# A change to a kernel

A Trainium2 kernel in Tile for eight cores. Each change is traced through the code before it is run; then its result is given, and at the end why.

## The kernel

This version passes the check below. Parts that the changes do not touch are left out, as marked.

~~~python
import concourse.bass as bass
import concourse.tile as tile
from concourse import mybir
from concourse.masks import make_identity
DT = mybir.dt
BF = DT.bfloat16
F32 = DT.float32
AF = mybir.ActivationFunctionType
ALU = mybir.AluOpType
AX = mybir.AxisListType
GROUPS = [list(range(8))]
NT = 2304
HS = 31
RT = 62
NTL = 38
NPAD = RT * NTL
NKP = 4
NQ = 5
PIECES = [(0, 2016), (2016, 2304)]
def input_shard_spec():
    ax = ("core_a", "core_b", "hbm")
    return {
        "L0_conv_mask": (ax, None, None),
        "L0_conv_Wq": (None, ax),
        "L0_conv_Wk": (None, ax),
        "L0_conv_bq": (ax,),
        "L0_conv_bk": (ax,),
        "L0_conv_Wv": (None, ax),
        "L0_conv_bv": (ax,),
        "L0_conv_dw_w": (None, None, None, ax),
        "L0_conv_dw_b": (ax,),
    }
def kernel(tc, ins, outs):
    nc = tc.nc
    pid = nc.partition_id()
    half = pid % 2
    bo = pid // 2
    x = ins["x"]
    xf = x[:, :, :, :].rearrange("b h w c -> (b h w) c")
    outf = outs[0][:, :, :, :].rearrange("b h w c -> (b h w) c")
    const = tc.sbuf_pool(name="const", bufs=1)
    cp = const.__enter__()
    dram = tc.tile_pool(name="dram", bufs=1, space=bass.MemoryType.DRAM)
    dp = dram.__enter__()
    def cct(shape, dtype, name):
        return cp.tile(shape, dtype, name=name)
    ident = cct([128, 128], BF, "ident")
    make_identity(nc, ident[:])
    identf = cct([128, 128], F32, "identf")
    nc.gpsimd.tensor_copy(identf[:], ident[:])
    ones = cct([128, 128], BF, "ones")
    nc.gpsimd.memset(ones[:], 1.0)
    onesf = cct([128, 128], F32, "onesf")
# ... lines 54 to 59 stand in the diff
    C = cct([128, NT], BF, "c")
    QX1 = cct([128, 2, NPAD], BF, "qx1")
    dm = cct([128, 2, 32], BF, "dm")
    Osb = cct([128, NPAD], BF, "osb")
    LPo = cct([128, NT], BF, "LPo")
    OT = cct([128, NT], BF, "OT")
    LT = cct([8, NT], BF, "LT")
    sendP = dp.tile([8, 16, NT], BF, name="sendP")
    sendO = [dp.tile([8, 16, n1 - n0], BF, name=f"sendO{j}") for j, (n0, n1) in enumerate(PIECES)]
    sendL = [dp.tile([8, n1 - n0], BF, name=f"sendL{j}") for j, (n0, n1) in enumerate(PIECES)]
    mask = ins["L0_conv_mask"]
    def load_kp(t):
        for h in range(2):
            m0 = t * RT + HS * h
            r = min(HS, NT - m0)
            if r > 0:
                for p in range(2):
# ... lines 77 to 104 stand in the diff
        def rot4(dst, src, eng):
            for s, f in ((0, 1.0), (1, 0.25)):
                eng.tensor_scalar_mul(dst[:, 0, s, :], src[:, s, :], f)
                d2 = dst[:, 1, s, :].rearrange("p (i two) -> p i two", two=2)
                s2 = src[:, s, :].rearrange("p (i two) -> p i two", two=2)
# ... lines 110 to 118 stand in the diff
        nc.vector.tensor_copy(BR[:, 3], brow[:, 3:4, :].to_broadcast([1, 8, 16]))
        bps = ps.tile([128, 4], F32, name="bps", tag="small")
        for k in range(4):
            nc.tensor.matmul(bps[:, k:k + 1], lhsT=BR[:, k].rearrange("p a b -> p (a b)"), rhs=ones[0:1, 0:1], start=True, stop=True)
# ... lines 123 to 159 stand in the diff
        ga = pp.tile([128, 2, 4], F32, name="ga")
        nc.vector.tensor_copy(ga[:].rearrange("p a b -> p (a b)"), gps[:])
        vr = pp.tile([128, 4], F32, name="vr")
# ... lines 163 to 261 stand in the diff
                    for s in range(2):
                        nc.sync.dma_start(out=sendP[2 * b + s, :, c * 1152:(c + 1) * 1152], in_=LPs[64 * c + 16 * b:64 * c + 16 * b + 16, :])
            with tc.collective(replica_groups=GROUPS, shared_outs=[LPo[:]], sems=1) as cc:
                (recv,) = cc.sems
                n = cc.remote_dma_broadcast_einops(LPo[:], sendP[:], remote_sem=recv, rearrange="R S c n -> S (R c) n")
                cc.wait_inc(recv, n, acquire=[LPo[:]])
        out.append(send)
        return out
    def exchange(j):
        n0, n1 = PIECES[j]
        for b in range(4):
            for s in range(2):
                nc.sync.dma_start(out=sendO[j][2 * b + s], in_=Osb[32 * b:32 * b + 16, n0:n1])
                nc.sync.dma_start(out=sendL[j][2 * b + s:2 * b + s + 1, :], in_=Osb[32 * b + 16:32 * b + 17, n0:n1])
        with tc.collective(replica_groups=GROUPS, shared_outs=[OT[:, n0:n1], LT[:, n0:n1]], sems=1) as cc:
            (recv,) = cc.sems
            n = cc.remote_dma_broadcast_einops(OT[:, n0:n1], sendO[j][:], remote_sem=recv, rearrange="R S c n -> S (R c) n")
            n += cc.remote_dma_broadcast_einops(LT[:, n0:n1], sendL[j][:], remote_sem=recv, rearrange="R S n -> S R n")
# ... lines 280 to 286 stand in the diff
        def build_q(t):
            nc.gpsimd.tensor_mul(Q[t % NQ][:], QX1[:, :, t * RT:t * RT + 32].unsqueeze(2).to_broadcast([128, 2, 2, 32]),
                                 dm[:].unsqueeze(1).to_broadcast([128, 2, 2, 32]))
        def s1_item(t, c):
            w = 512 if c < 4 else 256
            ns = nset(t)
            if c == 0:
                MX[t] = mp.tile([128, 2, 5], F32, name="mx")
            a = s1p.tile([128, 2, 512], F32, name="s1")
            for h in range(ns):
                for p in range(2):
                    nc.tensor.matmul(a[64 * p:64 * p + 64, h, 0:w], lhsT=Q[t % NQ][64 * h:64 * h + 64, p].rearrange("k b n -> k (b n)"),
                                     rhs=KP[t % NKP][64 * h:64 * h + 64, p, c * 512:c * 512 + w], start=True, stop=True)
            nc.vector.reduce_max(MX[t][:, 0:ns, c], a[:, 0:ns, 0:w], axis=AX.X)
            if c == 4:
                MR[t] = mp.tile([128, 2], BF, name="m2")
# ... lines 303 to 309 stand in the diff
            for h in range(ns):
                nc.sync.dma_start(out=Q[t % NQ][64 * h + 32:64 * h + 33].rearrange("o p b n -> o (p b n)"), in_=mr[h:h + 1, :])
        def st_item(t, k):
            ns = nset(t)
            if k == 0:
                P_[t] = ptp.tile([128, 2, 18, 4, 32], BF, name="P")
            nm = 4 if k < 4 else 2
            aa = [stp.tile([128, 4, 4, 32], F32, name="st") for _ in range(ns)]
            for j in range(nm):
                i = 4 * k + j
                for p in range(2):
                    for h in range(ns):
                        for u in range(2):
                            nc.tensor.matmul(aa[h][64 * u:64 * u + 64, j, 2 * p:2 * p + 2], lhsT=KP[t % NKP][64 * h:64 * h + 64, p, i * 128 + 64 * u:i * 128 + 64 * u + 64],
                                             rhs=Q[t % NQ][64 * h:64 * h + 64, p], start=True, stop=True)
            for h in range(ns):
# ... lines 326 to 363 stand in the diff
    def ct(shape, dtype, name):
        return lp_.tile(shape, dtype, name=name)
    XR = ct([128, 18, 128], F32, "xr")
    wo = ct([128, 128], BF, "wo")
    nc.gpsimd.dma_start(out=wo[:], in_=ins["L0_conv_Wo"][:, :])
    bor = ct([1, 128], BF, "bor")
    nc.gpsimd.dma_start(out=bor[:], in_=ins["L0_conv_bo"][:].unsqueeze(0))
    with tc.sbuf_pool(name="xrp", bufs=1) as pp, tc.psum_pool(name="xrps", bufs=2) as ps:
        xo = pp.tile([128, 18, 128], BF, name="xo")
        nc.gpsimd.dma_start(out=xo[:], in_=xf[bass.ds(bo * NT, NT), :].rearrange("(i p) c -> p i c", p=128))
        for g in range(6):
            pj = ps.tile([128, 3, 128], F32, name="pj4", tag="pj")
            for i in range(3):
                k = g * 3 + i
                nc.tensor.matmul(pj[:, i, :], lhsT=LPo[:, k * 128:(k + 1) * 128], rhs=wo[:], start=True, stop=False)
                nc.tensor.matmul(pj[:, i, :], lhsT=ones[0:1, :], rhs=bor[:], start=False, stop=False)
                nc.tensor.matmul(pj[:, i, :], lhsT=ident[:], rhs=xo[:, k, :], start=False, stop=True)
            nc.scalar.copy(XR[:, g * 3:(g + 1) * 3, :], pj[:])
    E8 = ct([8, 8, 16], BF, "E8")
    nc.gpsimd.tensor_copy(E8[:], ident[0:8, 0:8].unsqueeze(2).to_broadcast([8, 8, 16]))
    T = ct([128, 18, 128], F32, "T")
    tn = ct([128, 18, 128], BF, "tn")
    tnT = ct([128, NT], BF, "tnT")
    VB = ct([128, 18, 130], BF, "VB")
    QP = ct([128, 1152], BF, "QP")
    T2o = ct([128, 9, 128], F32, "T2o")
    def small_ln(pool, src, ntile, out_fn, eps, name):
        mvv = pool.tile([128, ntile, 2], F32, name=name + "mv")
        for i in range(ntile):
            stt = pool.tile([128, 6], F32, name=name + "st", tag=name + "st", bufs=4)
            nc.vector.bn_stats(stt[:], src[:, i, :])
            nc.vector.bn_aggr(mvv[:, i, :], stt[:])
        r = pool.tile([128, ntile], F32, name=name + "r")
        nc.scalar.activation(r[:], mvv[:, :, 1], AF.Ln, bias=eps[:])
        nc.scalar.activation(r[:], r[:], AF.Exp, scale=-0.5)
        nm = pool.tile([128, ntile], F32, name=name + "nm")
        nc.vector.tensor_mul(nm[:], mvv[:, :, 0], r[:])
        nc.vector.tensor_scalar_mul(nm[:], nm[:], -1.0)
        for i in range(ntile):
            out_fn(i, nm[:, i:i + 1], r[:, i:i + 1])
    with tc.sbuf_pool(name="p2", bufs=1) as pp, tc.psum_pool(name="p2ps", bufs=2) as ps:
        wqk = pp.tile([128, 3, 128], BF, name="wqk")
        nc.gpsimd.dma_start(out=wqk[:, 0, :], in_=ins["L1_attn_Wq"][:, :])
        nc.gpsimd.dma_start(out=wqk[:, 1, :], in_=ins["L1_attn_Wk"][:, :])
        nc.gpsimd.dma_start(out=wqk[:, 2, :], in_=ins["L1_attn_Wv"][:, :])
        brw = pp.tile([1, 2, 128], BF, name="brw")
        nc.gpsimd.dma_start(out=brw[:, 0, :], in_=ins["L1_attn_bq"][:].unsqueeze(0))
        nc.gpsimd.dma_start(out=brw[:, 1, :], in_=ins["L1_attn_bv"][:].unsqueeze(0))
        wT = pp.tile([128, 2, 128], BF, name="wT")
        tp = ps.tile([128, 2, 128], BF, name="tpw", tag="tp")
        for k in range(2):
            nc.tensor.transpose(tp[:, k, :], wqk[:, k, :], ident[:])
        nc.vector.tensor_copy(wT[:], tp[:])
        gp = ps.tile([128, 128], F32, name="gp", tag="mm")
        nc.tensor.matmul(gp[:], lhsT=wT[:, 0, :], rhs=wT[:, 1, :], start=True, stop=True)
        G = pp.tile([128, 128], BF, name="G")
        nc.vector.tensor_copy(G[:], gp[:])
        bq = pp.tile([128, 1], BF, name="bq")
        bp = ps.tile([128, 1], F32, name="bp", tag="mm")
        nc.tensor.matmul(bp[:], lhsT=brw[:, 0, :], rhs=ones[0:1, 0:1], start=True, stop=True)
        nc.vector.tensor_copy(bq[:], bp[:])
        bp2 = ps.tile([128, 1], F32, name="bp2", tag="mm")
        nc.tensor.matmul(bp2[:], lhsT=wT[:, 1, :], rhs=bq[:], start=True, stop=True)
        gcol = pp.tile([128, 1], F32, name="gcol")
        nc.vector.tensor_copy(gcol[:], bp2[:])
        bvp = ps.tile([128, 128], F32, name="bvp", tag="mm")
        nc.tensor.matmul(bvp[:], lhsT=ones[0:1, :], rhs=brw[:, 1, :], start=True, stop=True)
        bvb = pp.tile([128, 128], F32, name="bvb")
        nc.vector.tensor_copy(bvb[:], bvp[:])
        RL = pp.tile([8, NT], F32, name="RL")
        RB = pp.tile([8, NT], BF, name="RB")
        AT = pp.tile([128, NT], BF, name="AT")
        for g in range(6):
            sl = slice(g * 384, (g + 1) * 384)
            nc.scalar.activation(RL[:, sl], LT[:, sl], AF.Ln)
            nc.scalar.activation(RB[:, sl], RL[:, sl], AF.Exp, scale=-1.0)
            bc = ps.tile([128, 384], F32, name="bc", tag="mm")
            nc.tensor.matmul(bc[:], lhsT=E8[:].rearrange("p a b -> p (a b)"), rhs=RB[:, sl], start=True, stop=True)
            nc.vector.tensor_tensor(AT[:, sl], OT[:, sl], bc[:], ALU.mult)
            tt = ps.tile([128, 3, 128], F32, name="tt", tag="tt")
# ... lines 444 to 447 left out
        def ln1(i, nm, r):
            if i % 2 == 0:
                nc.scalar.activation(tn[:, i, :], T[:, i, :], AF.Identity, bias=nm, scale=r)
            else:
                nc.vector.tensor_scalar(tn[:, i, :], T[:, i, :], r, nm, ALU.mult, ALU.add)
        small_ln(pp, T, 18, ln1, eps5, "l1")
        for g in range(3):
            tp = ps.tile([128, 6, 128], BF, name="tp2", tag="tp")
            for i in range(6):
                nc.tensor.transpose(tp[:, i, :], tn[:, g * 6 + i, :], ident[:])
            nc.scalar.copy(tnT[:, g * 768:(g + 1) * 768], tp[:].rearrange("p a b -> p (a b)"))
        tnO = pp.tile([128, 1152], BF, name="tnO")
        nc.vector.tensor_copy(tnO[:], tnT[:, bass.ds(half * 1152, 1152)])
        for g in range(3):
            qp_ = ps.tile([128, 384], F32, name="qp", tag="mm")
# ... lines 463 to 465 left out
        for g in range(6):
            vp = ps.tile([128, 3, 128], F32, name="vp", tag="tt")
# ... lines 468 to 470 left out
            nc.scalar.copy(VB[:, g * 3:(g + 1) * 3, 0:128], vp[:])
        nc.gpsimd.tensor_add(T2o[:], T[:, bass.ds(half * 9, 9), :], bvb[:].unsqueeze(1).to_broadcast([128, 9, 128]))
    with tc.sbuf_pool(name="p3", bufs=2) as pp, tc.psum_pool(name="p3s1", bufs=2) as s1p, \
            tc.psum_pool(name="p3st", bufs=2) as stp, tc.psum_pool(name="p3pv", bufs=1) as pvp:
        for g in range(3):
            m = pp.tile([128, 3, 3], F32, name="m")
            for j in range(3):
                q = QP[:, (g * 3 + j) * 128:(g * 3 + j + 1) * 128]
                for c in range(2):
                    a = s1p.tile([128, 1024], F32, name="a")
                    for e in range(2):
                        c0 = c * 1024 + e * 512
                        nc.tensor.matmul(a[:, e * 512:(e + 1) * 512], lhsT=q, rhs=tnT[:, c0:c0 + 512], start=True, stop=True)
                    nc.vector.reduce_max(m[:, j, c:c + 1], a[:], axis=AX.X)
# ... lines 485 to 488 left out
            nc.vector.reduce_max(m[:, :, 2], a[:, 0:3, :], axis=AX.X)
            m2 = pp.tile([128, 3], F32, name="m2")
            nc.vector.reduce_max(m2[:], m[:], axis=AX.X)
            D = pp.tile([128, 3, 128], BF, name="D")
            for j in range(3):
                nc.vector.tensor_scalar(D[:, j, :], ident[:], m2[:, j:j + 1], -1.0, ALU.mult, ALU.mult)
            P = pp.tile([128, 18, 384], BF, name="P")
            pv = pvp.tile([128, 3, 130], F32, name="pv")
            for i in range(18):
                st = stp.tile([128, 384], F32, name="st")
                nc.tensor.matmul(st[:], lhsT=tnT[:, i * 128:(i + 1) * 128], rhs=QP[:, g * 384:(g + 1) * 384], start=True, stop=False)
                nc.tensor.matmul(st[:], lhsT=ones[:], rhs=D[:].rearrange("p a b -> p (a b)"), start=False, stop=True)
                nc.scalar.activation(P[:, i, :], st[:], AF.Exp)
                for j in range(3):
                    nc.tensor.matmul(pv[:, j, 0:129], lhsT=P[:, i, j * 128:(j + 1) * 128], rhs=VB[:, i, 0:129],
                                     start=(i == 0 and j == 0), stop=i == 17, skip_group_check=True)
            rl = pp.tile([128, 3, 1], F32, name="rl")
            nc.vector.reciprocal(rl[:], pv[:, :, 128:129])
            for j in range(3):
                nc.vector.scalar_tensor_tensor(T2o[:, g * 3 + j, :], pv[:, j, 0:128], rl[:, j, :], T2o[:, g * 3 + j, :], ALU.mult, ALU.add)
# ... lines 509 to 511 left out
    with tc.sbuf_pool(name="p4", bufs=1) as pp, tc.psum_pool(name="p4ps", bufs=2) as ps:
        W1 = pp.tile([128, 8, 256], BF, name="W1")
        nc.gpsimd.dma_start(out=W1[:], in_=ins["L1_ffn_W1"][:, :, :].rearrange("e d f -> d e f"))
        W2 = pp.tile([128, 8, 2, 128], BF, name="W2")
        nc.gpsimd.dma_start(out=W2[:], in_=ins["L1_ffn_W2"][:, :, :].rearrange("e (k p) d -> p e k d", p=128))
        b1r = pp.tile([16, 128], BF, name="b1r")
        nc.gpsimd.dma_start(out=b1r[:], in_=ins["L1_ffn_b1"][:, :].rearrange("e (k p) -> (e k) p", p=128))
        b2r = pp.tile([1, 8, 128], BF, name="b2r")
        nc.gpsimd.dma_start(out=b2r[:], in_=ins["L1_ffn_b2"][:, :].unsqueeze(0))
        gbr = pp.tile([1, 2, 128], BF, name="gbr")
        nc.gpsimd.dma_start(out=gbr[:, 0, :], in_=ins["L1_ffn_gamma"][:].unsqueeze(0))
        nc.gpsimd.dma_start(out=gbr[:, 1, :], in_=ins["L1_ffn_beta"][:].unsqueeze(0))
        wrb = pp.tile([128, 8], BF, name="wrb")
        nc.gpsimd.dma_start(out=wrb[:], in_=ins["L1_ffn_Wr"][:, :])
# ... lines 526 to 528 left out
        nc.gpsimd.dma_start(out=brb[:], in_=ins["L1_ffn_br"][:].unsqueeze(0))
        br = pp.tile([1, 8], F32, name="br")
        nc.gpsimd.tensor_copy(br[:], brb[:])
        b1p = ps.tile([128, 16], BF, name="b1p", tag="tp")
        nc.tensor.transpose(b1p[:], b1r[:], ident[0:16, 0:16])
        b1 = pp.tile([128, 8, 2], F32, name="b1")
        nc.vector.tensor_copy(b1[:].rearrange("p a b -> p (a b)"), b1p[:])
        gbp = ps.tile([128, 2, 128], F32, name="gbp", tag="mm")
# ... lines 537 to 540 left out
        def ln2(i, nm, r):
            if i % 2 == 0:
                nc.scalar.activation(u[:, i, :], T2o[:, i, :], AF.Identity, bias=nm, scale=r)
            else:
                nc.vector.tensor_scalar(u[:, i, :], T2o[:, i, :], r, nm, ALU.mult, ALU.add)
        small_ln(pp, T2o, 9, ln2, eps5, "l2")
        nc.vector.tensor_copy(ub[:], u[:])
        sp = ps.tile([128, 1], F32, name="sp", tag="mm")
# ... lines 549 to 557 left out
        for g in range(3):
            tp = ps.tile([128, 3, 128], BF, name="tp3", tag="tp")
            for i in range(3):
                nc.tensor.transpose(tp[:, i, :], ub[:, g * 3 + i, :], ident[:])
            nc.vector.tensor_copy(uT[:, g * 384:(g + 1) * 384], tp[:].rearrange("p a b -> p (a b)"))
        nc.gpsimd.tensor_add(T2o[:], T2o[:], gb[:, 1:2, :].to_broadcast([128, 9, 128]))
# ... lines 564 to 566 left out
        nc.vector.tensor_scalar_mul(m5[:, 0:4], m5[:, 0:4], 1.0 / NT)
        nc.vector.tensor_copy(m5[:, 4:5], m5[:, bass.ds(bo, 1)])
        lp = ps.tile([5, 8], F32, name="lp", tag="mm")
        nc.tensor.matmul(lp[:], lhsT=m5[:], rhs=wr[:], start=True, stop=False)
        nc.tensor.matmul(lp[:], lhsT=onesf[0:1, 0:5], rhs=br[:], start=False, stop=True)
        def softmax(src, np_, w, name, scale=None):
            mxx = pp.tile([np_, 1], F32, name=name + "m")
            nc.vector.reduce_max(mxx[:], src, axis=AX.X)
# ... lines 575 to 577 left out
            nc.scalar.activation(e[:], src, AF.Exp, bias=mxx[:], accum_out=s[:])
# ... lines 579 to 584 left out
        nc.vector.tensor_scalar(sel[:, 1:2], identf[0:5, 4:5], -float(NT), float(NT), ALU.mult, ALU.add)
        rp = ps.tile([1, 2, 8], F32, name="rp", tag="mm")
# ... lines 587 to 592 left out
        nc.vector.tensor_scalar(sc[:], sc[:], 1440.0, 1.0, ALU.mult, ALU.min)
# ... lines 594 to 599 left out
        wp = ps.tile([128, 2], F32, name="wp", tag="mm")
# ... lines 601 to 616 left out
        for g in range(3):
            for f in range(4):
                hp = ps.tile([128, 384], F32, name="hp", tag="hp")
                nc.tensor.matmul(hp[:], lhsT=W1s[:, f // 2, (f % 2) * 128:(f % 2 + 1) * 128], rhs=uT[:, g * 384:(g + 1) * 384], start=True, stop=True)
                nc.scalar.activation(HT[:, f, g * 384:(g + 1) * 384], hp[:], AF.Gelu, bias=b1s[:, f // 2, f % 2:f % 2 + 1])
        R = pp.tile([128, 9, 128], F32, name="R")
        for g in range(3):
            yp = ps.tile([128, 3, 128], F32, name="yp", tag="mm")
# ... lines 625 to 631 left out
        def ln3(i, nm, r):
            nc.vector.tensor_scalar(Z[:, i, :], R[:, i, :], r, nm, ALU.mult, ALU.add)
        small_ln(pp, R, 9, ln3, eps5, "l3")
        mine = pp.tile([128, 9, 128], BF, name="mine")
        nc.vector.tensor_mul(Z[:], Z[:], gb[:, 0:1, :].to_broadcast([128, 9, 128]))
# ... lines 637 to 642 left out
        for r in range(8):
            eng = nc.sync if r % 2 == 0 else nc.scalar
            eng.dma_start(out=outf[r * 1152:(r + 1) * 1152, :].rearrange("(i p) c -> p i c", p=128),
# ... lines 646 to 649 left out
~~~

## The check

Each version is built for the chip and then run in the instruction-level simulator with its race detector on. The run must end, and the outputs must be finite and agree with the reference within bounds. A version can fail by a data race, a semaphore race, a deadlock, NaN or inf, wrong values, a read of memory that it has not written, or a refusal by the build. The simulator fills memory that was never written with NaN and refuses most reads of bytes that still belong to an earlier tile. Tile gives a tile its slot at its first write; tiles of one tag take their slots in the order in which the code first writes them, while other ready work may be reordered; a deadlock over slots is found when the kernel is built.

## Change 1, to the kernel above

~~~diff
--- before.py
+++ after.py
@@ -54,6 +54,8 @@
     nc.gpsimd.memset(onesf[:], 1.0)
     eps5 = cct([128, 1], F32, "eps5")
     nc.gpsimd.memset(eps5[:], 1e-5)
+    mhalf = cct([128, 18], F32, "mhalf")
+    nc.gpsimd.memset(mhalf[:], -0.5)
     KP = [cct([128, 2, NT], BF, f"kp{j}") for j in range(NKP)]
     Q = [cct([128, 2, 2, 32], BF, f"q{j}") for j in range(NQ)]
     VA = cct([128, 18, 4, 32], BF, "va")
@@ -77,28 +79,62 @@
                     nc.sync.dma_start(out=KP[t % NKP][64 * h + 33:64 * h + 33 + r, p, :], in_=mask[0, m0:m0 + r, :])
     pro = tc.sbuf_pool(name="pro", bufs=1)
     pp = pro.__enter__()
-    with tc.sbuf_pool(name="pro2", bufs=2) as pp2, tc.psum_pool(name="props", bufs=2) as ps:
+    with tc.sbuf_pool(name="pro2", bufs=2) as pp2, tc.psum_pool(name="props", bufs=1) as ps:
         xt = [pp2.tile([128, 18, 128], BF, name=f"xt{b}", bufs=1) for b in range(4)]
-        qs = [nc.sync, nc.scalar, nc.sync, nc.scalar]
-        for b in range(4):
-            qs[b].dma_start(out=xt[b][:], in_=xf[b * NT:(b + 1) * NT, :].rearrange("(p i) c -> p i c", i=18))
         sc2 = pp2.tile([128, 2, 18, 16], BF, name="sc2", bufs=1)
-        for k, nm in enumerate(("L0_conv_cos", "L0_conv_sin")):
-            nc.gpsimd.dma_start(out=sc2[:, k], in_=ins[nm][:, :, :].rearrange("h w d -> (h w) d").rearrange("(p i) d -> p i d", i=18))
         wsm = pp.tile([128, 2, 16], BF, name="wsm")
+        brow = pp.tile([1, 4, 16], BF, name="brow")
+        wvh = pp.tile([128, 16], BF, name="wvh")
+        dww = pp.tile([25, 16], BF, name="dww")
+        def load_x(b, eng):
+            eng.dma_start(out=xt[b][:], in_=xf[b * NT:(b + 1) * NT, :].rearrange("(p i) c -> p i c", i=18))
+        load_x(0, nc.sync)
+        load_x(1, nc.scalar)
         nc.scalar.dma_start(out=wsm[:, 0, :], in_=ins["L0_conv_Wq"][:, :])
         nc.scalar.dma_start(out=wsm[:, 1, :], in_=ins["L0_conv_Wk"][:, :])
-        brow = pp.tile([1, 4, 16], BF, name="brow")
+        for k, nm in enumerate(("L0_conv_cos", "L0_conv_sin")):
+            nc.sync.dma_start(out=sc2[:, k], in_=ins[nm][:, :, :].rearrange("h w d -> (h w) d").rearrange("(p i) d -> p i d", i=18))
+        load_x(2, nc.sync)
         for k, nm in enumerate(("L0_conv_bq", "L0_conv_bk", "L0_conv_bv", "L0_conv_dw_b")):
             nc.scalar.dma_start(out=brow[:, k, :], in_=ins[nm][:].unsqueeze(0))
-        wvh = pp.tile([128, 16], BF, name="wvh")
         nc.scalar.dma_start(out=wvh[:], in_=ins["L0_conv_Wv"][:, :])
-        dww = pp.tile([25, 16], BF, name="dww")
         nc.scalar.dma_start(out=dww[:], in_=ins["L0_conv_dw_w"][:, :, :, :].rearrange("a b o c -> (a b o) c"))
+        load_x(3, nc.scalar)
+        ONE2, NEG2 = 1.001956939697265625, -1.001956939697265625
+        def fill(eng, ap, v):
+            eng.memset(ap.bitcast(F32), v)
         WB = pp.tile([128, 2, 4, 2, 4, 16], BF, name="WB")
-        nc.gpsimd.memset(WB[:], 0.0)
+        fill(nc.vector, WB[:].rearrange("p a b c d e -> p (a b c d e)"), 0.0)
+        fill(nc.vector, KP[0][:].rearrange("p a b -> p (a b)"), NEG2)
+        fill(nc.vector, QX1[:].rearrange("p a b -> p (a b)"), ONE2)
+        for h in range(2):
+            nc.vector.memset(QX1[64 * h:64 * h + 32, :, NT - HS:], 0.0)
+        gm = pp.tile([128, 128], F32, name="gm")
+        nc.gpsimd.memset(gm[:], 0.25)
+        gmv = gm[:].rearrange("p (g f) -> p g f", f=4)
+        nc.gpsimd.affine_select(out=gmv, in_=gmv, compare_op=ALU.is_ge, fill=0.0, base=0,
+                                pattern=[[-4, 32], [0, 4]], channel_multiplier=1)
+        nc.gpsimd.affine_select(out=gmv, in_=gmv, compare_op=ALU.is_ge, fill=0.0, base=3,
+                                pattern=[[4, 32], [0, 4]], channel_multiplier=-1)
+        nc.gpsimd.memset(dm[:], 0.0)
+        dsum = pp.tile([128, 2], F32, name="dsum")
+        for h in range(2):
+            r = slice(64 * h, 64 * h + 32)
+            nc.vector.reduce_sum(dsum[r, :], ident[r, r].rearrange("p (b d) -> p b d", d=16), axis=AX.X)
+            nc.gpsimd.tensor_copy(dm[r, :, 0:HS], dsum[r, :].unsqueeze(2).to_broadcast([32, 2, HS]))
+            nc.gpsimd.tensor_copy(dm[64 * h + 32:64 * h + 64, :, 0:HS], ident[64 * h + 32:64 * h + 64, 64 * h + 33:64 * h + 64].unsqueeze(1).to_broadcast([32, 2, HS]))
+        for j in range(1, NKP):
+            fill(nc.gpsimd, KP[j][:].rearrange("p a b -> p (a b)"), NEG2)
+        fill(nc.gpsimd, VA[:].rearrange("p a b c -> p (a b c)"), 0.0)
+        nc.gpsimd.memset(VA[:, :, :, 16:17], 1.0)
         WVP = pp.tile([128, 4, 2, 4, 16], BF, name="WVP")
-        nc.gpsimd.memset(WVP[:], 0.0)
+        fill(nc.gpsimd, WVP[:].rearrange("p a b c d -> p (a b c d)"), 0.0)
+        VP = pp.tile([128, 53, 52], BF, name="VP")
+        fill(nc.gpsimd, VP[:].rearrange("p a b -> p (a b)"), 0.0)
+        for b in range(4):
+            nc.gpsimd.tensor_copy(WVP[:, b, :, b, :], wvh[:].unsqueeze(1).to_broadcast([128, 2, 16]))
+        dw8 = pp.tile([25, 8, 16], BF, name="dw8")
+        nc.gpsimd.tensor_copy(dw8[:], dww[:].unsqueeze(1).to_broadcast([25, 8, 16]))
         wr4 = pp.tile([128, 2, 2, 16], BF, name="wr4")
         BR = pp.tile([1, 4, 8, 16], BF, name="BR")
         br4 = pp.tile([1, 2, 2, 16], BF, name="br4")
@@ -110,9 +146,34 @@
                 eng.tensor_scalar_mul(d2[:, :, 0], s2[:, :, 1], -f)
                 eng.tensor_scalar_mul(d2[:, :, 1], s2[:, :, 0], f)
         rot4(wr4, wsm, nc.vector)
-        rot4(br4, brow, nc.vector)
         for b in range(4):
             nc.vector.tensor_copy(WB[:, :, b, :, b, :], wr4[:])
+        mv = pp.tile([128, 4, 2], F32, name="mv")
+        xT = [pp2.tile([128, 128, 18], BF, name=f"xT{b}", bufs=1) for b in range(4)]
+        CS = [pp2.tile([128, 128, 18], BF, name=f"CS{k}", bufs=1) for k in range(2)]
+        def batch_in(b):
+            st = pp2.tile([128, 6, 6], F32, name="st")
+            for g in range(3):
+                tp = ps.tile([128, 6, 128], BF, name="tp", tag="tp", bufs=4)
+                for i in range(6):
+                    nc.tensor.transpose(tp[:, i, :], xt[b][:, g * 6 + i, :], ident[:])
+                for s in range(2):
+                    nc.vector.bn_stats(st[:, g * 2 + s, :], tp[:, s * 3:(s + 1) * 3, :].rearrange("c i p -> c (i p)"))
+                nc.scalar.copy(xT[b][:, :, g * 6:(g + 1) * 6], tp[:].rearrange("c i p -> c p i"))
+            nc.vector.bn_aggr(mv[:, b, :], st[:].rearrange("p a b -> p (a b)"))
+        def tables(k):
+            sc8 = pp2.tile([128, 18, 8, 16], BF, name="sc8", bufs=1)
+            nc.vector.tensor_copy(sc8[:], sc2[:, k].unsqueeze(2).to_broadcast([128, 18, 8, 16]))
+            for g in range(3):
+                tp = ps.tile([128, 6, 128], BF, name="tp", tag="tp", bufs=4)
+                for i in range(6):
+                    nc.tensor.transpose(tp[:, i, :], sc8[:, g * 6 + i].rearrange("p a d -> p (a d)"), ident[:])
+                nc.scalar.copy(CS[k][:, :, g * 6:(g + 1) * 6], tp[:].rearrange("c i p -> c p i"))
+        batch_in(0)
+        tables(0)
+        batch_in(1)
+        tables(1)
+        rot4(br4, brow, nc.vector)
         for r in range(2):
             nc.vector.tensor_copy(BR[:, r].rearrange("p (s b) d -> p s b d", s=2), br4[:, r].unsqueeze(2).to_broadcast([1, 2, 4, 16]))
         nc.vector.tensor_copy(BR[:, 2], brow[:, 2:3, :].to_broadcast([1, 8, 16]))
@@ -123,37 +184,11 @@
         bcol = pp.tile([128, 5], F32, name="bcol")
         nc.vector.tensor_copy(bcol[:, 0:4], bps[:])
         nc.vector.tensor_add(bcol[:, 4:5], bcol[:, 2:3], bcol[:, 3:4])
-        CS = [pp2.tile([128, 128, 18], BF, name=f"CS{k}", bufs=1) for k in range(2)]
-        for k in range(2):
-            sc8 = pp2.tile([128, 18, 8, 16], BF, name="sc8")
-            nc.vector.tensor_copy(sc8[:], sc2[:, k].unsqueeze(2).to_broadcast([128, 18, 8, 16]))
-            for g in range(3):
-                tp = ps.tile([128, 6, 128], BF, name="tp", tag="tp")
-                for i in range(6):
-                    nc.tensor.transpose(tp[:, i, :], sc8[:, g * 6 + i].rearrange("p a d -> p (a d)"), ident[:])
-                nc.scalar.copy(CS[k][:, :, g * 6:(g + 1) * 6], tp[:].rearrange("c i p -> c p i"))
-        mv = pp.tile([128, 4, 2], F32, name="mv")
-        xT = [pp2.tile([128, 128, 18], BF, name=f"xT{b}", bufs=1) for b in range(4)]
-        for b in range(4):
-            st = pp2.tile([128, 6, 6], F32, name="st")
-            for g in range(3):
-                tp = ps.tile([128, 6, 128], BF, name="tp", tag="tp")
-                for i in range(6):
-                    nc.tensor.transpose(tp[:, i, :], xt[b][:, g * 6 + i, :], ident[:])
-                nc.scalar.copy(xT[b][:, :, g * 6:(g + 1) * 6], tp[:].rearrange("c i p -> c p i"))
-                for s in range(2):
-                    nc.vector.bn_stats(st[:, g * 2 + s, :], tp[:, s * 3:(s + 1) * 3, :].rearrange("c i p -> c (i p)"))
-            nc.vector.bn_aggr(mv[:, b, :], st[:].rearrange("p a b -> p (a b)"))
-        gm = pp.tile([128, 128], F32, name="gm")
-        nc.gpsimd.memset(gm[:], 0.25)
-        gmv = gm[:].rearrange("p (g f) -> p g f", f=4)
-        nc.gpsimd.affine_select(out=gmv, in_=gmv, compare_op=ALU.is_ge, fill=0.0, base=0,
-                                pattern=[[-4, 32], [0, 4]], channel_multiplier=1)
-        nc.gpsimd.affine_select(out=gmv, in_=gmv, compare_op=ALU.is_ge, fill=0.0, base=3,
-                                pattern=[[4, 32], [0, 4]], channel_multiplier=-1)
+        batch_in(2)
+        batch_in(3)
         me = pp.tile([128, 2, 4], F32, name="me")
+        nc.vector.tensor_mul(me[:, 1, :], mv[:, :, 0], mv[:, :, 0])
         nc.vector.tensor_copy(me[:, 0, :], mv[:, :, 0])
-        nc.vector.tensor_mul(me[:, 1, :], mv[:, :, 0], mv[:, :, 0])
         nc.vector.tensor_add(me[:, 1, :], me[:, 1, :], mv[:, :, 1])
         gps = ps.tile([128, 8], F32, name="gps", tag="small")
         nc.tensor.matmul(gps[:], lhsT=gm[:], rhs=me[:].rearrange("p a b -> p (a b)"), start=True, stop=True)
@@ -163,99 +198,88 @@
         nc.vector.tensor_mul(vr[:], ga[:, 0, :], ga[:, 0, :])
         nc.vector.tensor_sub(vr[:], ga[:, 1, :], vr[:])
         rs = pp.tile([128, 4], F32, name="rs")
-        nc.scalar.activation(rs[:], vr[:], AF.Ln, bias=eps5[:])
-        nc.scalar.activation(rs[:], rs[:], AF.Exp, scale=-0.5)
+        nc.vector.tensor_scalar_add(vr[:], vr[:], 1e-5)
+        nc.gpsimd.tensor_tensor(rs[:], vr[:], mhalf[:, 0:4], ALU.pow)
         nmr = pp.tile([128, 4], F32, name="nmr")
-        nc.vector.tensor_mul(nmr[:], ga[:, 0, :], rs[:])
-        nc.vector.tensor_scalar_mul(nmr[:], nmr[:], -1.0)
+        nc.vector.scalar_tensor_tensor(nmr[:], ga[:, 0, :], -1.0, rs[:], ALU.mult, ALU.mult)
         xn = pp.tile([128, 4, NT], BF, name="xn")
-        for b in range(4):
-            nc.vector.tensor_scalar(xn[:, b, :], xT[b][:].rearrange("c p i -> c (p i)"), rs[:, b:b + 1], nmr[:, b:b + 1], ALU.mult, ALU.add)
-        nc.gpsimd.memset(QX1[:, :, NT - HS:], 0.0)
-        for h in range(2):
-            nc.gpsimd.memset(QX1[64 * h + 32:64 * h + 64, :, :], 1.0)
+        for b in (3, 0, 1, 2):
+            xs = xT[b][:].rearrange("c p i -> c (p i)")
+            if b == 3:
+                nc.scalar.activation(xn[:, b, :], xs, AF.Identity, bias=nmr[:, b:b + 1], scale=rs[:, b:b + 1])
+            else:
+                nc.vector.tensor_scalar(xn[:, b, :], xs, rs[:, b:b + 1], nmr[:, b:b + 1], ALU.mult, ALU.add)
+        def spread(a, b, js):
+            for h in range(2):
+                for p in range(2):
+                    for j in js:
+                        nc.sync.dma_start(out=KP[j][64 * h:64 * h + 32, p, a:b], in_=C[64 + 32 * p:96 + 32 * p, a:b])
+        def spread_q(a, b):
+            for h in range(2):
+                e = min(b, NT - HS * h)
+                for p in range(2):
+                    nc.scalar.dma_start(out=QX1[64 * h:64 * h + 32, p, a:e], in_=C[32 * p:32 * p + 32, a + HS * h:e + HS * h])
+        load_kp(0)
         chunks = [(c * 512, min(512, NT - c * 512)) for c in range(5)]
         for c0, cw in chunks:
             ab = []
             for r in range(2):
-                pj = ps.tile([128, 512], F32, name=f"pj{r}", tag=f"pj{r}", bufs=1)
+                pj = ps.tile([128, 512], F32, name=f"pj{r}", tag=f"pj{r}")
                 for b in range(4):
                     nc.tensor.matmul(pj[:, 0:cw], lhsT=WB[:, r, b].rearrange("p a b d -> p (a b d)"), rhs=xn[:, b, c0:c0 + cw],
                                      start=b == 0, stop=b == 3)
                 t = pp2.tile([128, 512], F32, name=f"ab{r}")
                 nc.vector.scalar_tensor_tensor(t[:, 0:cw], pj[:, 0:cw], bcol[:, r:r + 1], CS[r][:].rearrange("c p i -> c (p i)")[:, c0:c0 + cw], ALU.add, ALU.mult)
                 ab.append(t)
-            nc.vector.tensor_add(C[:, c0:c0 + cw], ab[0][:, 0:cw], ab[1][:, 0:cw])
-        for p in range(2):
-            for h in range(2):
-                nc.scalar.dma_start(out=QX1[64 * h:64 * h + 32, p, 0:NT - HS * h], in_=C[32 * p:32 * p + 32, HS * h:NT])
-        for j in range(NKP):
-            for p in range(2):
-                for h in range(2):
-                    nc.sync.dma_start(out=KP[j][64 * h:64 * h + 32, p, :], in_=C[64 + 32 * p:96 + 32 * p, :])
-        for j in range(NKP):
-            for h in range(2):
-                nc.gpsimd.memset(KP[j][64 * h + 32:64 * h + 33], -1.0)
+            eng = nc.vector if c0 == 2048 else nc.gpsimd
+            eng.tensor_add(C[:, c0:c0 + cw], ab[0][:, 0:cw], ab[1][:, 0:cw])
+            if c0 == 1024:
+                spread(0, 1536, [0])
+                spread_q(0, 1500)
+        spread(1536, NT, [0])
+        spread_q(1500, NT)
+        for j in range(1, NKP):
             load_kp(j)
-        nc.gpsimd.memset(dm[:], 0.0)
-        dsum = pp.tile([128, 2], F32, name="dsum")
-        for h in range(2):
-            r = slice(64 * h, 64 * h + 32)
-            nc.vector.reduce_sum(dsum[r, :], ident[r, r].rearrange("p (b d) -> p b d", d=16), axis=AX.X)
-            nc.gpsimd.tensor_copy(dm[r, :, 0:HS], dsum[r, :].unsqueeze(2).to_broadcast([32, 2, HS]))
-            nc.gpsimd.tensor_copy(dm[64 * h + 32:64 * h + 64, :, 0:HS], ident[64 * h + 32:64 * h + 64, 64 * h + 33:64 * h + 64].unsqueeze(1).to_broadcast([32, 2, HS]))
-        nc.gpsimd.memset(VA[:], 0.0)
-        nc.gpsimd.memset(VA[:, :, :, 16:17], 1.0)
+            spread(0, NT, [j])
         for b in range(4):
-            pv = ps.tile([128, 18, 16], F32, name="pvv", tag="tp")
+            pv = ps.tile([128, 18, 16], F32, name="pvv", tag="tp", bufs=4)
             for i in range(18):
                 nc.tensor.matmul(pv[:, i, :], lhsT=xn[:, b, i * 128:(i + 1) * 128], rhs=wvh[:], start=True, stop=True)
             nc.scalar.copy(VA[:, :, b, 0:16], pv[:])
-        for b in range(4):
-            nc.gpsimd.tensor_copy(WVP[:, b, :, b, :], wvh[:].unsqueeze(1).to_broadcast([128, 2, 16]))
-        dw8 = pp.tile([25, 8, 16], BF, name="dw8")
-        nc.gpsimd.tensor_copy(dw8[:], dww[:].unsqueeze(1).to_broadcast([25, 8, 16]))
         wps = ps.tile([128, 32], BF, name="wps", tag="small")
         nc.tensor.transpose(wps[:, 0:25], dw8[:].rearrange("p a d -> p (a d)"), ident[0:25, 0:25])
         dwT = pp.tile([128, 6, 5], F32, name="dwT")
         nc.gpsimd.memset(dwT[:, 5, :], 0.0)
         nc.vector.tensor_copy(dwT[:, 0:5, :].rearrange("p a b -> p (a b)"), wps[:, 0:25])
         DG = pp.tile([128, 3, 5, 64], BF, name="DG")
+        LPs = pp.tile([128, 1152], BF, name="LPs")
+    def build_dg():
         for s in range(2):
             r = slice(64 * s, 64 * s + 64)
             for j in range(3):
                 nc.gpsimd.tensor_mul(DG[r, j], ident[r, 64 * s:64 * s + 64].unsqueeze(1).to_broadcast([64, 5, 64]),
                                      dwT[r, 2 * j + s, :].unsqueeze(2).to_broadcast([64, 5, 64]))
-        VP = pp.tile([128, 53, 52], BF, name="VP")
-        nc.gpsimd.memset(VP[:], 0.0)
-        LPs = pp.tile([128, 1152], BF, name="LPs")
-    def lepe_items(stp):
+    def lepe_items(pool):
         out = []
         for c in range(6):
-            box = []
-            def vproj(b, c=c, box=box):
-                if b == 0:
-                    box.append(stp.tile([128, 8, 48], F32, name="lv", tag="st"))
-                pj = box[0]
-                nc.tensor.matmul(pj[:].rearrange("p a b -> p (a b)"), lhsT=WVP[:, b].rearrange("p a b d -> p (a b d)"),
-                                 rhs=xn[:, b, c * 384:(c + 1) * 384], start=b == 0, stop=b == 3)
-                if b == 3:
-                    nc.scalar.activation(VP[0:64, 2 + c * 8:10 + c * 8, 2:50], pj[0:64], AF.Identity, bias=bcol[0:64, 2:3])
-                    nc.scalar.activation(VP[64:128, 1 + c * 8:9 + c * 8, 2:50], pj[64:128], AF.Identity, bias=bcol[64:128, 2:3])
-            out += [lambda b=b, f=vproj: f(b) for b in range(4)]
-        for q in range(3):
-            box = []
-            def conv(k, q=q, box=box):
-                if k == 0:
-                    box.append(stp.tile([128, 8, 48], F32, name="lc", tag="st"))
-                pj = box[0]
-                j, kx = divmod(k, 5)
-                for c in range(2):
-                    y0 = 24 * c + 8 * q + 2 * j
-                    nc.tensor.matmul(pj[64 * c:64 * c + 64], lhsT=DG[:, j, kx, :], rhs=VP[:, y0:y0 + 8, kx:kx + 48], start=k == 0, stop=k == 14)
-                if k == 14:
-                    nc.scalar.activation(LPs[:, q * 384:(q + 1) * 384], pj[:].rearrange("p a b -> p (a b)"), AF.Identity, bias=bcol[:, 4:5])
-            out += [lambda k=k, f=conv: f(k) for k in range(15)]
+            def vproj(c=c):
+                pj = pool.tile([128, 8, 48], F32, name="lv", tag="aux")
+                for b in range(4):
+                    nc.tensor.matmul(pj[:].rearrange("p a b -> p (a b)"), lhsT=WVP[:, b].rearrange("p a b d -> p (a b d)"),
+                                     rhs=xn[:, b, c * 384:(c + 1) * 384], start=b == 0, stop=b == 3)
+                nc.scalar.activation(VP[0:64, 2 + c * 8:10 + c * 8, 2:50], pj[0:64], AF.Identity, bias=bcol[0:64, 2:3])
+                nc.scalar.activation(VP[64:128, 1 + c * 8:9 + c * 8, 2:50], pj[64:128], AF.Identity, bias=bcol[64:128, 2:3])
+            out.append(vproj)
+        for q in range(12):
+            def conv(q=q):
+                pj = pool.tile([128, 2, 48], F32, name="lc", tag="aux")
+                for k in range(15):
+                    j, kx = divmod(k, 5)
+                    for c in range(2):
+                        y0 = 24 * c + 2 * q + 2 * j
+                        nc.tensor.matmul(pj[64 * c:64 * c + 64], lhsT=DG[:, j, kx, :], rhs=VP[:, y0:y0 + 2, kx:kx + 48], start=k == 0, stop=k == 14)
+                nc.scalar.activation(LPs[:, q * 96:(q + 1) * 96], pj[:].rearrange("p a b -> p (a b)"), AF.Identity, bias=bcol[:, 4:5])
+            out.append(conv)
         def send():
             for c in range(2):
                 for b in range(4):
@@ -280,7 +304,7 @@
             cc.wait_inc(recv, n, acquire=[OT[:, n0:n1], LT[:, n0:n1]])
     with tc.sbuf_pool(name="pt", bufs=2) as ptp, tc.sbuf_pool(name="mxp", bufs=4) as mp, \
             tc.psum_pool(name="s1", bufs=2) as s1p, tc.psum_pool(name="stp", bufs=3) as stp, \
-            tc.psum_pool(name="pvp", bufs=1) as pvp:
+            tc.psum_pool(name="auxp", bufs=1) as auxp:
         MX, MR, P_, PV_ = {}, {}, {}, {}
         def nset(t):
             return 2 if t * RT + HS < NT else 1
@@ -303,7 +327,7 @@
                 nc.vector.reduce_max(MR[t][:, 0:ns], MX[t][:, 0:ns], axis=AX.X)
         def tr_item(t):
             ns = nset(t)
-            tr = stp.tile([2, 128], F32, name="tr", tag="st")
+            tr = auxp.tile([2, 128], F32, name="tr", tag="aux")
             nc.tensor.matmul(tr[0:ns], lhsT=MR[t][:, 0:ns], rhs=ident[:], start=True, stop=True)
             mr = mp.tile([2, 128], BF, name="mr")
             nc.scalar.copy(mr[0:ns], tr[0:ns])
@@ -326,38 +350,40 @@
                 nc.scalar.activation(P_[t][:, h, 4 * k:4 * k + nm], aa[h][:, 0:nm], AF.Exp)
             if k == 4 and t + NKP < NTL:
                 load_kp(t + NKP)
-        def pv_item(t):
+        def pv_item(t, part):
             ns = nset(t)
-            pv = pvp.tile([128, 2, 32], F32, name="pv")
-            for i in range(18):
+            if part == 0:
+                PV_[t] = auxp.tile([128, 2, 32], F32, name="pv", tag="aux")
+            pv = PV_[t]
+            for i in range(9 * part, 9 * part + 9):
                 for b in range(4):
                     nc.tensor.matmul(pv[32 * b:32 * b + 32, 0:ns], lhsT=VA[:, i, b, :], rhs=P_[t][:, 0:ns, i, b, :], start=i == 0, stop=i == 17)
-            nc.scalar.copy(Osb[:, t * RT:t * RT + HS * ns].rearrange("p (s n) -> p s n", s=ns), pv[:, 0:ns, 0:HS])
-            if t in PIECE_AT:
-                exchange(PIECE_AT[t])
+            if part == 1:
+                nc.scalar.copy(Osb[:, t * RT:t * RT + HS * ns].rearrange("p (s n) -> p s n", s=ns), pv[:, 0:ns, 0:HS])
+                if t in PIECE_AT:
+                    exchange(PIECE_AT[t])
         PIECE_AT = {-(-n1 // RT) - 1: j for j, (n0, n1) in enumerate(PIECES)}
         LAG = 2
         build_q(0)
         build_q(1)
-        lep = lepe_items(stp)
+        build_q(2)
+        build_dg()
+        lep = lepe_items(auxp)
         with tc.manual_schedule(engines={mybir.EngineType.PE}):
             for t in range(NTL + LAG + 1):
-                if t + 2 < NTL:
+                if 0 < t and t + 2 < NTL:
                     build_q(t + 2)
                 for c in range(5):
                     if t < NTL:
                         s1_item(t, c)
                     if LAG <= t < NTL + LAG:
                         st_item(t - LAG, c)
-                    if c == 1:
-                        if t >= LAG + 1:
-                            pv_item(t - LAG - 1)
-                        if 1 <= t <= NTL:
-                            tr_item(t - 1)
-                        if t >= 3:
-                            for _ in range(4):
-                                if lep:
-                                    lep.pop(0)()
+                    if c == 0 and t >= 3 and lep:
+                        lep.pop(0)()
+                    if c == 1 and 1 <= t <= NTL:
+                        tr_item(t - 1)
+                    if c in (2, 3) and t >= LAG + 1:
+                        pv_item(t - LAG - 1, c - 2)
     pro.__exit__(None, None, None)
     late = tc.sbuf_pool(name="late", bufs=1)
     lp_ = late.__enter__()
~~~

### Trace

1. Hunks in order.
 - Hunk 1: new const `mhalf` [128,18] F32, memset to -0.5.
 - Hunk 2: `props` bufs 2→1; loads are reordered, and cos/sin go from gpsimd to sync; `fill` does F32-bitcast memsets of `WB`, `KP`, `QX1`, `VA`, `WVP`, `VP`; `gm` and `dm` are built earlier.
 - Hunk 3: `batch_in` and `tables`, tag "tp" with bufs=4, one `sc8` slot; `rot4(br4…)` is later.
 - Hunk 4: the old CS and transpose loops go; two writes of `me` swap.
 - Hunk 5: rsqrt by `ALU.pow` on GpSimd; `xn` split between ScalarE and VectorE; `spread`, `spread_q`; the -1.0 memsets of `KP` and the 1.0 memsets of `QX1` go; `build_dg`; LePE items become 6+12+1.
 - Hunks 6 to 8: pool `pvp` becomes `auxp` (one slot, tag "aux"), taken by `tr`, `pv`, `lv`, `lc`; `pv_item` is split in two; the main loop is reordered.

2. PSUM space. In `props`: "tp" four slots of 6·128·2 = 1536 B, one bank each; "small", "pj0", "pj1" one bank each, 7 in all. In the main loop: `s1` is 2·512·4 = 4096 B, two banks, times 2 = 4; `stp` 3; "aux" 1. The total is 8 banks, exactly what the Trainium skill's PSUM page gives. This fits.

3. Does one aux slot deadlock under the manual PE order? At a middle trip, t=10: c=0 runs one lep item (tile written and evacuated by ScalarE); c=1 `tr`, evacuated by `nc.scalar.copy(mr[0:ns]…)`; c=2 `pv` part 0; c=3 part 1, evacuated to `Osb`. Nothing takes aux between the two parts. At t=3, `tr_item(2)` sits between lep item 0 and `pv_item(0,0)`. At t=40 only `pv_item(37,…)` remains. Each holder is released by a ScalarE copy that needs only earlier PE work. `start=i == 0` clears the bits of quadrant b only, and i=0 is in part 0, so part 1 accumulates. This closes.

4. Q rotation. `build_q(0..2)` comes first, then t=1 builds 3. At t, slot (t+2)%5 equals (t-3)%5, whose last `st_item` ran at trip t-1. The slot is free by then.

5. LePE. 19 items start at t=3, so `send` is at t=21; exchange 0 comes after `PIECE_AT` t = 33-1 = 32, when `pv_item(32,1)` runs in trip 35. Convolution q=11, c=1, j=2: y0 = 24+22+4 = 50, rows 50 to 51 of 53. `LPs` columns 11·96 to 1152. `DG` is written by `build_dg()` before the first conv, from `dwT` in pool `pro`, which is still open. In bounds.

6. `spread` and `spread_q`. After c0=1024, `C` holds columns 0 to 1535. `spread(0,1536,[0])` reads those. `spread_q(0,1500)` with h=1 reads up to column 1531. The rest: h=1, e=2273, reads up to 2304. All written first.

7. `pow`. `vr` gets +1e-5, then `tensor_tensor(rs, vr, mhalf[:,0:4], pow)` reads SBUF F32 only, so GpSimd touches no PSUM. Whether the builder offers pow on that engine is not something the Trainium skill says. `mhalf` is fully written. No fault follows from the printed lines.

8. Queue change for cos/sin. The skill's DMA page allows a cast only from GpSimd. Is the source BF? `x`, `Wq` and `mask` already go to BF tiles on sync or scalar; the dtype of `L0_conv_cos` is not printed. This stays an open point, not a finding.

9. `fill`. `eng.memset(ap.bitcast(F32), v)` with `ONE2, NEG2 = 1.001956939697265625, -1.001956939697265625`. Zero fills are the same bytes in either type. Element counts are even: `VP` 53·52 = 2756, `KP` 4608, `QX1` 2·2356. The non-zero constants need the bit pattern with both halves 0x3F80 (bf16 1.0). That is 1 + 0x3F80/2^23 = 1 + 16256/8388608 = 1.0019378662109375. The constant printed is 1.001956939697265625. Is it the same? Its fraction is 1/512 + 1/262144 = 513/262144 = 16416/8388608, and 16416 = 0x4020. So the word is 0x3F804020.

10. Halves of that word. High half 0x3F80 is 1.0. Low half 0x4020 has exponent 128 and mantissa 0x20/0x80, which is 2·1.25 = 2.5. With the low half at the lower address, even elements become 2.5 and odd ones 1.0. For `NEG2` the word is 0xBF804020: even elements +2.5, odd elements -1.0.

11. Are these bytes overwritten before use? In `KP`, `spread` writes rows 64h to 64h+31, and `load_kp` rows 64h+33 onward. Row 64h+32 keeps the fill; the old `memset(KP[j][64 * h + 32:64 * h + 33], -1.0)` is removed and no printed line replaces it. In `QX1`, the new memset covers only rows 64h to 64h+31 from column 2273, and `spread_q` writes the same rows; rows 64h+32 to 64h+63 keep the fill.

12. Who reads them? `build_q` multiplies `QX1` by `dm`. For row 64h+32+r, `dm` is `ident[64h+32+r, 64h+33+d]`, one where d = r-1. Row 64h+32 of Q is therefore zero, so `s1_item` is not disturbed by row 32. Rows 33 onward select the mask row with factor `QX1`: column t·62+n, even n gives 2.5, so half the queries see 2.5 × mask. Then the DMA puts the row maximum m into row 64h+32 of `Q[t % NQ]`, and `st_item` multiplies it by `KP` row 64h+32: odd keys get -m as before, even keys get +2.5·m. After `Exp` even keys carry an extra factor e^(3.5·m) within one softmax row. This factor does not cancel between even and odd keys.

13. The damage runs from `P_` through `pv`, `Osb` and the exchange to all cores' `OT` and `LT`. Finite or infinite? `Exp` overflows F32 only if s + 2.5·m passes about 88, so m near 25; the printed lines do not give the input scale. Scores of ordinary size after group norm and a 0.25 factor stay finite, and the quotient is finite too.

14. Races at the fills: VectorE or GpSimd fill, then DMA into the same tile; Tile orders those by access history. `pv` and `tr` use the same bank, but slot release orders them. No hazard found.

15. Weighing: spaces, slots, loops and orders close. Certain on every schedule is the fill constant of step 9, which leaves 2.5 instead of 1.0 (or -1.0) in every even element of the row that subtracts the maximum and of the mask selectors. Less certain are the cos/sin source dtype and `pow`. The forecast is a run that ends with finite outputs whose attention part is wrong.

Verdict before the run: it gives wrong values (chance of passing: 8 in 100).

### Result

The version produced NaN or inf.

~~~text
concourse.bass_interp.WorkerFailure: Worker process crashed during simulation: 1 (exit code 1), 2 (exit code 1), 3 (exit code 1), 4 (exit code 1), 5 (exit code 1), 6 (exit code 1), 7 (exit code 1), 8 (exit code 1)
Worker 1 raised bass_rust.NonfiniteError: dt.float32@st_763_set:[[512, 128], [1, 512]]_acted has 31744 nonfinite elements, 48.4375%
(The other workers' errors are in this exception's `raised`, and on stderr.)
~~~

## Trying a fix

Steps 9 to 12 found it. `st_763_set` is `st_item`'s [128, 512] tile, named after `Exp`: 64 even keys in each of 4 key tiles × 4 batches × 31 queries = 31744 nonfinite elements, 48.4375%. Step 13's finite guess fails. Both constants must repeat the bf16 halves: 0x3F803F80 and 0xBF80BF80.

~~~diff
--- before.py
+++ after.py
@@ -101,5 +101,6 @@
         nc.scalar.dma_start(out=dww[:], in_=ins["L0_conv_dw_w"][:, :, :, :].rearrange("a b o c -> (a b o) c"))
         load_x(3, nc.scalar)
-        ONE2, NEG2 = 1.001956939697265625, -1.001956939697265625
+        ONE2 = 1.0 + 127.0 / 65536.0
+        NEG2 = -(1.0 + (127.0 + 0.0) / 65536.0)
         def fill(eng, ap, v):
             eng.memset(ap.bitcast(F32), v)
~~~

1 + 127/65536 is 1 + 16256/2^23, exact in F32, word 0x3F803F80; its negative is 0xBF80BF80. So `KP` row 64h+32 holds -1.0 and the `QX1` selector rows hold 1.0 at even and odd elements alike. No space, slot or count changes. What remains is a fault hidden behind the first: the exchange, the convolution in the shared `aux` slot, or values. The run got past the build and `pow`, which weighs towards passing. Chance of passing: 88 in 100.

The patched version produced NaN or inf.

~~~text
concourse.bass_interp.WorkerFailure: Worker process crashed during simulation: 1 (exit code 1), 2 (exit code 1), 3 (exit code 1), 4 (exit code 1), 5 (exit code 1), 6 (exit code 1), 7 (exit code 1), 8 (exit code 1)
Worker 1 raised bass_rust.NonfiniteError: dt.float32@st_763_set:[[512, 128], [1, 512]]_acted has 31679 nonfinite elements, 48.33831787109375%
(The other workers' errors are in this exception's `raised`, and on stderr.)
~~~

### A second try, on top of the first

The first try named the right line, but its patch fell short: `ONE2` is cured and `NEG2` is not. The count fell only from 31744 to 31679, 65 fewer, still almost half of 128·512. The word 0xBF80BF80 is not the negative of 0x3F803F80. The low half of a negative pair carries its own sign bit, which lies in the F32 mantissa. The mantissa is therefore 0xBF80 = 49024, and 49024/2^23 = 383/65536. Negating 1 + 127/65536 gave 0xBF803F80, so even columns of `KP` row 64h+32 hold +1.0 and `st_item` adds m there instead of subtracting it; `Exp` overflows on the even keys. Every `KP` tile is filled with `NEG2`, so the constant is the one place. It has to be -(1 + 383/65536).

~~~diff
--- before.py
+++ after.py
@@ -102,5 +102,5 @@
         load_x(3, nc.scalar)
         ONE2 = 1.0 + 127.0 / 65536.0
-        NEG2 = -(1.0 + (127.0 + 0.0) / 65536.0)
+        NEG2 = -(1.0 + 383.0 / 65536.0)
         def fill(eng, ap, v):
             eng.memset(ap.bitcast(F32), v)
~~~

383/65536 is 49024/2^23, exact in F32, so the word is 0xBF80BF80 and both bf16 halves are -1.0, as the removed memset left them. `ONE2` stays 0x3F803F80. Each key then loses the same m before `Exp`, which stays finite. Nothing but a constant changes, so no space or order moves. A later fault in the exchange, the convolution or the values may still be hidden, since no run has got past the first `st` tiles. Chance of passing: 89 in 100.

The patched version passed the check.

The pass confirms that with `NEG2` at -(1 + 383/65536) and `ONE2` at 1 + 127/65536 the rest of the change holds in the simulator; the patched version was not run on a chip. The patch cures the fault and gives up nothing. The first forecast's "its negative is 0xBF80BF80" is false: it is 0xBF803F80. "No run has got past the first `st` tiles" goes beyond the messages, which do not place `st_763_set` in that order.

## Why change 1 failed

The rule comes from the code's arithmetic: an F32 fill of a bf16 tile writes two separate bf16 values, so each half needs its own sign, exponent and mantissa. Negating the F32 value flips the upper half's sign only. Before the change, bf16 memsets of -1.0 and 1.0 protected these rows. On a chip the same words would be stored and the softmax would be wrong, so harm is not confined to the checker (not run).

The trace in hindsight. Steps 9 to 12 reach the cause, but step 9's "The non-zero constants need the bit pattern with both halves 0x3F80" is false for `NEG2`, whose halves must both be 0xBF80; the step works out the wanted pattern for the positive constant only. The pattern for `NEG2` needed its own line, and the first try lost a run there.

Step 13 goes wrong: "Scores of ordinary size after group norm and a 0.25 factor stay finite" was assumed. The printed code bounds neither the weights, the mask nor m. The row exists to subtract the maximum before `AF.Exp`, so a wrong sign there gave overflow at least equal weight with finite wrong values. Step 15's forecast of finite outputs, and the verdict, rest on the same assumption and are false.

The threshold is also loose. "m near 25" holds only for a key whose score is about m (3.5·m ≈ 88.7); a key with score near 0 needs m of about 35.5. The first try's run shows more: with +m in place of +2.5·m, overflow needs score + m above about 88.7. No score exceeds m beyond rounding, so m was above about 44 wherever it overflowed.

The two points left open, the cos/sin dtype on `nc.sync` and `ALU.pow` on GpSimd, are untouched by the patched version, which passes, so neither fails this check.

To carry over. When a bf16 memset is widened to a packed F32 constant, decode both 16-bit halves of the constant, and do so again for its negative: negating the F32 value changes the sign of the upper half only. If a wrong half feeds the term that subtracts a maximum before `Exp`, do not assume finite results unless the input scale is known.
